# A change to a kernel

A Trainium2 kernel in raw Bass. Each change is traced through the code before it is run; then its result is given, and at the end why.

## The inputs

From the reference program:

~~~python
kernel_name = 'mk_vit_tower_d1_tok_img1024_r4_26cbeb'
~~~

The reference program's inputs, by name, type and shape:

~~~text
x: float32 [32, 3, 112, 112]
L0_tok_W: float32 [256, 768]
L0_tok_b: float32 [256]
L0_attn_w_attn: float32 [256, 768]
L0_attn_w_proj: float32 [256, 256]
L0_attn_lambda_q1: float32 [8]
L0_attn_lambda_q2: float32 [8]
L0_attn_lambda_k1: float32 [8]
L0_attn_lambda_k2: float32 [8]
L0_attn_gamma: float32 [16]
L0_ffn_Wg: float32 [16, 256]
L0_ffn_We_gate: float32 [16, 128, 256]
L0_ffn_We_up: float32 [16, 128, 256]
L0_ffn_We_down: float32 [16, 256, 128]
L0_ffn_Ws_gate: float32 [512, 256]
L0_ffn_Ws_up: float32 [512, 256]
L0_ffn_Ws_down: float32 [256, 512]
L0_ffn_Wsg: float32 [1, 256]
~~~

## The kernel

This version passes the check below. Parts that the changes do not touch are left out, as marked.

~~~python
from contextlib import ExitStack
import concourse.bass as bass
from concourse import mybir
F32 = mybir.dt.float32
F32R = mybir.dt.float32r
BF16 = mybir.dt.bfloat16
I32 = mybir.dt.int32
U32 = mybir.dt.uint32
ALU = mybir.AluOpType
ACT = mybir.ActivationFunctionType
AX = mybir.AxisListType
IMAGES, S, D, PIX = 32, 49, 256, 768
TOK = IMAGES * S
TT = 2 * S
NT = TOK // TT
WTP = 3
KP = PIX // 128
KD = D // 128
HP = 8
VW = 34
VN = 64
SLOT = 64
PARTS = 6
QPART = (0, 0, 1, 1, 0, 2)
KPART = (0, 1, 0, 1, 2, 0)
CHUNK = 4 * S
NCHUNK = TOK // CHUNK
E, TOPK, HID, SH_HID = 16, 2, 128, 512
BLK = 128
BX = 8
NBLK = (TOK * TOPK + E * (BLK - 1)) // BLK
ROW = D + 1
PADROW = 1 << 20
SH = 8 * S
NSH = TOK // SH
SB = SH_HID // 128
EGU = E * KD * 2 * HID
WE = EGU + E * D
SGU = SB * KD * 2 * HID
WSH = SGU + SB * D
STG = 1024
YG = 2
EPS = 1e-5
LAMBDA_INIT = 0.8 - 0.6
BIG = -1e30
C_ID = 0
C_UP = C_ID + 128
C_ONE = C_UP + 128
C_SEL = C_ONE + 128
C_MASK = C_SEL + 128
C_RESET = C_MASK + S
C_IOTA = C_RESET + E * NT
C_BLK = C_IOTA + E
C_TOK = C_BLK + NBLK
C_END = C_TOK + TOPK * NT
# ... lines 56 to 70 left out
def build(nc, xt, wt, tb, wa, wp, gam, lam, wg, we, wsh, cst, out):
    ctx = ExitStack()
    with ctx:
        V, A, T, G, SP = nc.vector, nc.scalar, nc.tensor, nc.gpsimd, nc.sync
        def sem(name):
            return ctx.enter_context(nc.semaphore(name))
        def bc(ap, shape):
            return ap.broadcast_to(shape)
        slots_x = nc.dram_tensor("slots_x", (NBLK * BLK, ROW), F32, kind="Internal").ap()
        picked = nc.dram_tensor("picked", (TOPK * TOK, D), F32, kind="Internal").ap()
        floor = (nc.sbuf_base + 31) // 32 * 32
        ceiling = nc.sbuf_usable_end // 32 * 32
        class Zone:
            def __init__(self, start, end):
                self.at, self.end = start, end
            def take(self, name, shape, dt=F32):
                size = 2 if dt == BF16 else 4
                for n in shape[1:]:
                    size *= n
                t = nc.alloc_sbuf_tensor_at(name, shape, dt, offset=self.at)
                self.at += (size + 31) // 32 * 32
                assert self.at <= self.end, (name, self.at - self.end)
                return t
# ... lines 94 to 107 left out
        woff = keep("woff", [1, NBLK // BX + 1, 2 * BX], I32)
        one_bf = keep("one_bf", [128, 128], BF16)
        up_bf = keep("up_bf", [128, 128], BF16)
        shared = Zone(kept.at, ceiling)
# ... lines 112 to 165 left out
        PT = [ea(f"PT{n}", [TT, 4, 128]) for n in range(2)]
        rz = ea("rz", [128, 2, 8])
        on = ea("on", [128, 2, 8, 16])
# ... lines 169 to 190 left out
        h2T = ea("h2T", [128, KD, TT])
        late = Zone(shared.at, ceiling)
        la = late.take
        we_h = la("we_h", [128, EGU], F32R)
        we_raw = Zone(late.at, ceiling).take("we_raw", [128, EGU])
        we_l = la("we_l", [128, EGU], F32R)
        we_d = la("we_d", [128, E * D])
        sgl = la("sgl", [128, SH])
        hs = la("hs", [128, SH])
        hs_h = [la(f"hs_h{n}", [128, SB, SH], F32R) for n in range(2)]
# ... lines 201 to 216 left out
        eid = ma("eid", [1, NBLK // BX, BX])
# ... lines 218 to 221 left out
        ez1 = ma("ez1", [TT, NT])
        bx = [la(f"bx{n}", [BLK, ROW]) for n in range(BX)]
        ba = Zone(kept.at, shared.at).take
        bxT_h = [ba(f"bxT_h{n}", [128, KD, BLK], F32R) for n in range(4)]
        bxT_l = [ba(f"bxT_l{n}", [128, KD, BLK], F32R) for n in range(4)]
        bsg = [ba(f"bsg{n}", [BLK, HID]) for n in range(2)]
        bh = [ba(f"bh{n}", [BLK, HID]) for n in range(2)]
        bhT = [ba(f"bhT{n}", [HID, BLK]) for n in range(2)]
        by = [ba(f"by{n}", [BLK, D]) for n in range(4)]
        yt = [ba(f"yt{n}", [TT, TOPK, YG, D]) for n in range(NT // YG)]
        bank = [ctx.enter_context(nc.psum_tensor(f"bank{n}", [128, 512], F32)) for n in range(4)]
        pair = ctx.enter_context(nc.psum_tensor("pair", [128, 2, 512], F32))
        bank += [pair[:, n, :] for n in range(2)]
        bank += [ctx.enter_context(nc.psum_tensor(f"bank{n}", [128, 512], F32)) for n in (6, 7)]
# ... lines 236 to 243 left out
        padded, ids_made = sem("padded"), sem("ids_made")
# ... lines 245 to 256 left out
        scored, maxed, centred, turned, exped, weighed = (
            sem(n) for n in ("scored", "maxed", "centred", "turned", "exped", "weighed"))
# ... lines 259 to 271 left out
        gate_diff, slots_known, eids_known, weights_known, routing = (
            sem(n) for n in ("gate_diff", "slots_known", "eids_known", "weights_known", "routing"))
        chosen = sem("chosen")
        counted, e_exp = sem("counted"), sem("e_exp")
        scattered, ids_moved = sem("scattered"), sem("ids_moved")
        wsh_in, we_in = sem("wsh_in"), [sem(f"we_in{n}") for n in range(WE // STG)]
        wsh_hi, wsh_lo, w_hi, w_lo = (sem(n) for n in ("wsh_hi", "wsh_lo", "w_hi", "w_lo"))
        sh_g, sh_u, sh_silu, sh_h, sh_hi, sh_lo, sh_y, sh_acc = (
            sem(n) for n in ("sh_g", "sh_u", "sh_silu", "sh_h", "sh_hi", "sh_lo", "sh_y", "sh_acc"))
        bx_in = [sem(f"bx_in{n}") for n in range(BX)]
        b_turned, b_hi, b_lo, b_gu, b_silu, b_h, b_hturned, b_hT, b_y, b_ykept = (
            sem("b_" + n) for n in ("turned", "hi", "lo", "gu", "silu", "h", "hturned", "hT", "y", "ykept"))
        by_out = [sem(f"by_out{n}") for n in range(4)]
        y_in = [sem(f"y_in{n}") for n in range(NT // YG)]
        part_sum, fin_done, fin_out = sem("part_sum"), sem("fin_done"), sem("fin_out")
        def need(eng, s, value):
            if isinstance(value, int) and value <= 0:
                return
            eng.wait_ge(s, value)
        NW, NG, NS = WE // STG, EGU // STG, WSH // STG
        DOWN_LAG = 5
        NU = NSH * SB
        assert NU == NT and NG * 2 == NU
        def pipeline(eng, steps, count, mod, lead, lag, peel, begin=None):
            def turn(b, q):
                if begin and q == 0:
                    begin(b)
                for ahead, step in steps:
                    if isinstance(b, int) and not 0 <= b + ahead < count:
                        continue
                    step(b + ahead, (q + ahead) % mod)
            for b in range(-lead, peel):
                turn(b, b % mod)
            with eng.Fori(peel // mod, count // mod - 1) as t:
                for q in range(mod):
                    turn(mod * t + q, q)
            for b in range(count - mod, count + lag):
                turn(b, b % mod)
        def embedding(eng, steps):
            pipeline(eng, steps, NT, 2, 1, 3, 4)
        def blocks(eng, steps, begin=None):
            pipeline(eng, steps, NBLK, BX, 2, 2, BX, begin)
        def shared_expert(eng, gate_up, down, split=None):
            for u in range(NU + DOWN_LAG):
                if u < NU:
                    gate_up(u // SB, u % SB, u)
                    if split and u % 2 == 0:
                        split(u // 2)
                if u >= DOWN_LAG:
                    down(u - DOWN_LAG)
        POSTS = (("N", -3),), (("A", -2),), (("P", -2),), (("n", -2), ("G", -3), ("R", -1)), \
            (("N", -2),), (("A", -1),), (("P", -1),), (("n", -1), ("G", -2), ("R", 0))
        LAST_POSTS = (("N", -3),), (("A", -2),), (("P", -2),), (("R", -1), ("n", -2), ("G", -3)), \
            (("N", -2), ("A", -1)), (("P", -1),), (("n", -1), ("G", -2)), (("N", -1), ("G", -1))
        def attention(eng, *steps):
            def half(c, k, cc, last):
                for kind, *lag, step in steps:
                    if kind == "half":
# ... lines 330 to 342 left out
            def chunk(c, cc):
                for k in range(8):
                    half(c, k, cc, isinstance(c, int) and c >= NCHUNK - 1)
# ... lines 346 to 354 left out
        def _(sp):
            def row(value):
                return value if isinstance(value, int) else sp.snap(value)
            def load_x(i, b):
                r = row(i * 128)
                need(sp, x_lo, i - 1)
                need(sp, x_hi, i - 1)
                sp.dma_start(xr[b][:].rearrange("p k t -> p (k t)"), xt[bass.ds(r, 128), :]).then_inc(x_in[b], 16)
# ... lines 363 to 379 left out
            def load_vx(n, c):
                tile = row(2 * c + n // 2)
                free = row(8 * c - 6 + 2 * n)
                sp.wait_ge(v_kept, NT)
                need(sp, weighed, free)
                r = 49 * (n % 2)
                for j in range(2):
                    sp.dma_start(vx[n][49 * j:49 * j + 49, j, 0:HP * VW],
                                 vst[r:r + 49, bass.ds(tile, 1), :, :].rearrange("p a b c -> p (a b c)")).then_inc(vx_in[n], 16)
# ... lines 389 to 402 left out
            for n in range(4):
                load_vx(n, 0)
            def chunk(c, cc, last=False):
                if not last:
                    stack(c + 1, 1 - cc)
                for p in range(2):
                    if not last:
                        load_vx(2 * p, c + 1)
                        load_vx(2 * p + 1, c + 1)
# ... lines 412 to 419 left out
            sp.wait_ge(h2T_lo, NT)
            sp.wait_ge(padded, 16 * NT // 2)
            for n in range(NW):
                to = we_raw[:, n * STG:(n + 1) * STG] if n < NG else we_d[:, (n - NG) * STG:(n - NG + 1) * STG]
                sp.dma_start(to, we[:, n * STG:(n + 1) * STG]).then_inc(we_in[n], 16)
            def load_block(b):
                if b >= BX:
                    sp.wait_ge(by_out[b % 4], 16 * ((b - BX) // 4 + 1))
                sp.dma_start(bx[b % BX][:], slots_x[b * BLK:(b + 1) * BLK, :]).then_inc(bx_in[b % BX], 16)
            sp.wait_ge(eids_known, 3)
            sp.wait_ge(weights_known, 2)
            sp.wait_ge(scattered, 16 * TOPK * NT)
            for b in range(NBLK):
                load_block(b)
            for q in range(4):
                sp.wait_ge(by_out[q], 16 * NBLK // 4)
            for g in range(NT // YG):
                for k in range(TOPK):
                    row0 = k * TOK + g * YG * TT
                    sp.dma_start(yt[g][:, k], picked[row0:row0 + YG * TT, :].rearrange("(t p) d -> p t d", t=YG)).then_inc(y_in[g], 16)
            for g in range(NT // YG):
                sp.wait_ge(fin_done, YG * (g + 1))
                sp.dma_start(out[g * YG * TT:(g + 1) * YG * TT, :].rearrange("(t p) d -> p t d", t=YG),
                             h[:, g * YG:(g + 1) * YG, :]).then_inc(fin_out, 16)
            sp.wait_ge(fin_out, 16 * NT // YG)
        @block.gpsimd
        def _(pool):
            def split_lo(i, b):
                pool.wait_ge(x_hi, i + 1)
                need(pool, embedded, i - 1)
                G.tensor_tensor(x_l[b][:], xr[b][:], x_h[b][:].bitcast(F32), ALU.subtract).then_inc(x_lo, 1)
            split_lo(0, 0)
            split_lo(1, 1)
# ... lines 453 to 455 left out
            G.memset(pad[:, 0:D], 0.0).then_inc(pool_init, 1)
            G.memset(pad[:].bitcast(U32)[:, D:ROW], PADROW).then_inc(pool_init, 1)
            G.memset(three[:], 3.0).then_inc(pool_init, 1)
            G.memset(woff[:], 0).then_inc(pool_init, 1)
# ... lines 460 to 481 left out
            def norm_pair(t):
                G.dma_start(padx[bass.ds(t, 1)].rearrange("a p r d -> (a p) r d"), pad[:].unsqueeze(1).broadcast_to([128, 5, ROW])).then_inc(padded, 16)
                norm_tile(2 * t, 0)
                norm_tile(2 * t + 1, 1)
            for n in range(NS):
                pool.wait_ge(wsh_hi, n + 1)
                cols = slice(n * STG, (n + 1) * STG)
                G.tensor_tensor(wsh_l[:, cols], wsh_raw[:, cols], wsh_h[:, cols].bitcast(F32), ALU.subtract).then_inc(wsh_lo, 1)
            norm_pair(0)
            with pool.Fori(1, NT // 2) as t:
                norm_pair(t)
            pool.wait_ge(slots_known, 1)
            pool.wait_ge(padded, 16 * NT // 2)
            pool.wait_ge(ids_made, 2)
            for k in range(TOPK):
                if k == 1:
                    pool.wait_ge(scattered, 16 * NT)
                    G.tensor_copy(hn2x[:].bitcast(U32)[:, :, D], ids[:, 1, :]).then_inc(ids_moved, 1)
                    pool.wait_ge(ids_moved, 1)
                for i in range(NT):
                    G.indirect_dma_start(out=slots_x, out_offset=bass.IndirectOffsetOnAxis(ap=slot_u[:, k, i:i + 1], axis=0),
                                         in_=hn2x[:, i, :], in_offset=None).then_inc(scattered, 16)
            for b in range(NBLK):
                pool.wait_ge(b_ykept, b + 1)
                pool.wait_ge(bx_in[b % BX], 16 * (b // BX + 1))
                G.indirect_dma_start(out=picked, out_offset=bass.IndirectOffsetOnAxis(ap=bx[b % BX][:].bitcast(U32)[:, D:ROW], axis=0),
                                     in_=by[b % 4][:], in_offset=None, bounds_check=TOPK * TOK - 1, oob_is_err=False).then_inc(by_out[b % 4], 16)
        @block.scalar
        def _(act):
            A.preload_act_table_set("natural_log_exp_and_others")
            for n in range(WTP):
                k = slice(n * KP // WTP, (n + 1) * KP // WTP)
                if n == 0:
                    act.wait_ge(x_in[0], 16)
                    A.activation(x_h[0][:], xr[0][:], ACT.Copy).then_inc(x_hi, 1)
                act.wait_ge(wt_in[n], 16)
                A.activation(wt_h[:, k], wraw[:].rearrange("p (k n) -> p k n", k=KP)[:, k], ACT.Copy).then_inc(wt_hi, 1)
            def split_x(i, b):
                if isinstance(i, int) and i == 0:
                    return
                act.wait_ge(x_in[b], 8 * i + 16 - 8 * b)
                need(act, embedded, i - 1)
                A.activation(x_h[b][:], xr[b][:], ACT.Copy).then_inc(x_hi, 1)
            def split_wa(i, b):
                if isinstance(i, int) and i == 2:
                    act.wait_ge(wa_in, 16)
                    A.activation(wa_h[:], war[:], ACT.Copy).then_inc(wa_hi, 1)
            def guess(i, b):
                act.wait_ge(h_var, i + 1)
                A.activation(ln1[b][:], ve1[b][:], ACT.Ln).then_inc(h_ln, 1)
                act.wait_ge(h_ln, i + 1)
                need(act, h_newton, 3 * i - 3)
                A.activation(y1[b][:], ln1[b][:], ACT.Exp, scale=-0.5).then_inc(h_guess, 1)
            def keep_hT(i, b):
                act.wait_ge(hn_turned, i + 1)
                A.activation(hT_h[:, :, bass.ds(i * TT, TT)],
                             bank[4 + b][:, 0:KD * TT].rearrange("p (k t) -> p k t", k=KD), ACT.Copy).then_inc(hT_hi, 1)
            def part_0(c, m, cc):
                act.wait_ge(qk_made, 4 * c + m + 1)
                need(act, stacked[1 - cc], 192 * (c + cc))
                A.activation(parts[:, m, 0, :], bank[6 + m % 2][:, 0:CHUNK], ACT.Copy,
                             scale=0.125 if m < 2 else 1.0).then_inc(part0, 1)
            def part_1(c, m, cc):
                act.wait_ge(rest1, 4 * c + m + 1)
                A.activation(parts[:, m, 1, :], rest[m % 2][:], ACT.Copy).then_inc(part1, 1)
            def first_qk(m):
                def step(i, b):
                    if isinstance(i, int) and i == NT - 1:
                        for n in (m, m + 1):
                            part_0(0, n, 0)
                            part_1(0, n, 0)
                return step
# ... lines 554 to 566 left out
            def exp_half(c, k, cc):
                u, b = 8 * c + k, k % 2
                act.wait_ge(turned, u + 1)
                need(act, weighed, u - 1)
                A.activation(PT[b][:].rearrange("p a t -> p (a t)"), bank[2 + b][0:TT, :], ACT.Exp).then_inc(exped, 1)
            def post(what, tile, b, c, k):
# ... lines 573 to 589 left out
                elif what == "N":
                    act.wait_ge(hn2_turned, tile + 1)
                    need(act, h2T_lo, tile)
                    need(act, gated, tile)
                    A.activation(h2T[:].rearrange("p k t -> p (k t)"), bank[6 + b][:, 0:KD * TT], ACT.Copy).then_inc(h2T_done, 1)
                    A.activation(hn2x[:, bass.ds(tile, 1), 0:D].rearrange("p a n -> p (a n)"), hn2w[b][:], ACT.Copy).then_inc(hn2_kept, 1)
                    act.wait_ge(h2T_done, tile + 1)
                    A.activation(hn2T_h[:, :, bass.ds(tile * TT, TT)], h2T[:], ACT.Copy).then_inc(h2T_hi, 1)
                elif what == "G":
                    act.wait_ge(gated, tile + 1)
                    A.activation(logits[:, bass.ds(tile, 1), :].rearrange("p a n -> p (a n)"),
                                 bank[7 - b][0:TT, 0:E + 1], ACT.Copy).then_inc(logit_done, 1)
            attention(act, ("qk", 0, part_0), ("half", 1, exp_half), ("qk", 0, part_1), ("post", post))
            act.wait_ge(gate_diff, 1)
            A.activation(ed[:], dl[:], ACT.Exp).then_inc(e_exp, 1)
            A.activation(ez[:], logits[:, :, E], ACT.Exp, scale=-1.0).then_inc(e_exp, 1)
            def split_expert(n):
                act.wait_ge(we_in[n], 16)
                A.activation(we_h[:, n * STG:(n + 1) * STG], we_raw[:, n * STG:(n + 1) * STG], ACT.Copy).then_inc(w_hi, 1)
            def shared_gate_up(c, b, u):
                act.wait_ge(sh_g, u + 1)
                need(act, sh_h, u)
                A.activation(sgl[:], bank[(2 * b) % 4][:, 0:SH], ACT.Silu).then_inc(sh_silu, 1)
                act.wait_ge(sh_h, u + 1)
                need(act, sh_y, 4 * (c - 1))
                A.activation(hs_h[c % 2][:, b, :], hs[:], ACT.Copy).then_inc(sh_hi, 1)
            shared_expert(act, shared_gate_up, lambda t: None, split_expert)
            def block_hi(b, q):
                act.wait_ge(b_turned, b + 1)
                need(act, b_gu, b - 3)
                A.activation(bxT_h[q % 4][:].rearrange("p k t -> p (k t)"), bank[q % 2][:, 0:D], ACT.Copy).then_inc(b_hi, 1)
            def block_silu(b, q):
                par = q % 2
                act.wait_ge(b_gu, b + 1)
                need(act, b_h, b - 1)
                A.activation(bsg[par][:], bank[2 + par][:, 0:HID], ACT.Silu).then_inc(b_silu, 1)
            def block_hT(b, q):
                par = q % 2
                act.wait_ge(b_hturned, b + 1)
                need(act, b_y, b - 1)
                A.activation(bhT[par][:], bank[4 + par][:, 0:BLK], ACT.Copy).then_inc(b_hT, 1)
            blocks(act, [(2, block_hi), (0, block_silu), (-1, block_hT)])
        @block.vector
        def _(dve):
            for n in range(WTP):
                k = slice(n * KP // WTP, (n + 1) * KP // WTP)
                dve.wait_ge(wt_hi, n + 1)
                V.tensor_tensor(wt_l[:, k], wraw[:].rearrange("p (k n) -> p k n", k=KP)[:, k],
                                wt_h[:, k].bitcast(F32), ALU.subtract).then_inc(wt_lo, 1)
            dve.wait_ge(small_in, 64)
            def h_of(i):
                return h[:, bass.ds(i, 1), :].rearrange("p a n -> p (a n)")
            def embed_out(i, b):
                dve.wait_ge(embedded, i + 1)
                V.tensor_tensor(h_of(i), bank[6 + b][0:TT, 0:D], bias[:], ALU.add).then_inc(h_done, 1)
            def stats(i, b):
                dve.wait_ge(small_in, 64)
                dve.wait_ge(h_done, i + 1)
                V.bn_stats(st1[b][:], h_of(i)).then_inc(h_stats, 1)
            def aggregate(i, b):
                dve.wait_ge(small_in, 64)
                dve.wait_ge(h_stats, i + 1)
                V.bn_aggr(mv1[b][:], st1[b][:]).then_inc(h_aggr, 1)
            def variance(i, b):
                dve.wait_ge(h_aggr, i + 1)
                V.tensor_scalar(ve1[b][:], mv1[b][:, 1:2], EPS, None, ALU.add).then_inc(h_var, 1)
            def newton_a(i, b):
                dve.wait_ge(h_guess, i + 1)
                V.scalar_tensor_tensor(yx1[b][:], y1[b][:], ve1[b][:], y1[b][:], ALU.mult, ALU.mult).then_inc(h_newton, 1)
            def newton_b(i, b):
                dve.wait_ge(h_newton, 3 * i + 1)
                V.tensor_scalar(yn1[b][:], yx1[b][:], -0.5, 1.5, ALU.mult, ALU.add).then_inc(h_newton, 1)
            def newton_c(i, b):
                dve.wait_ge(h_newton, 3 * i + 2)
                V.tensor_tensor(rs1[b][:], y1[b][:], yn1[b][:], ALU.mult).then_inc(h_newton, 1)
            def norm(i, b):
                dve.wait_ge(h_newton, 3 * i + 3)
                need(dve, hn_turned, i - 1)
                V.tensor_scalar(hn[b][:], h_of(i), mv1[b][:, 0:1], rs1[b][:], ALU.subtract, ALU.mult).then_inc(hn_done, 1)
            def keep_lo(i, b):
                dve.wait_ge(hT_hi, i + 1)
                V.tensor_tensor(hT_l[:, :, bass.ds(i * TT, TT)],
                                bank[4 + b][:, 0:KD * TT].rearrange("p (k t) -> p k t", k=KD),
                                hT_h[:, :, bass.ds(i * TT, TT)].bitcast(F32), ALU.subtract).then_inc(hT_lo, 1)
            def split_wa(i, b):
                if isinstance(i, int) and i == 2:
                    dve.wait_ge(wa_hi, 1)
                    V.tensor_tensor(wa_l[:], war[:], wa_h[:].bitcast(F32), ALU.subtract).then_inc(wa_lo, 1)
            def qk_rest(c, m, cc):
                dve.wait_ge(part0, 4 * c + m + 1)
                V.scalar_tensor_tensor(rest[m % 2][:], bank[6 + m % 2][:, 0:CHUNK], 0.125 if m < 2 else 1.0, parts[:, m, 0, :],
                                       ALU.mult, ALU.subtract).then_inc(rest1, 1)
            def part_2(c, m, cc):
                dve.wait_ge(part1, 4 * c + m + 1)
                V.tensor_tensor(parts[:, m, 2, :], rest[m % 2][:], parts[:, m, 1, :], ALU.subtract).then_inc(part2, 1)
            def first_qk(m):
                def step(i, b):
                    if isinstance(i, int) and i == NT - 1:
                        for n in (m, m + 1):
                            qk_rest(0, n, 0)
                            part_2(0, n, 0)
                return step
# ... lines 692 to 713 left out
            def halves(c, k):
                return 8 * c + k, k % 2, bank[k % 2][:, 0:8 * S].rearrange("p (m s) -> p m s", m=8)
            def row_max(c, k, cc):
                u, b, s3 = halves(c, k)
                dve.wait_ge(scored, u + 1)
                V.tensor_reduce(smax[b][:], s3, AX.X, ALU.max).then_inc(maxed, 1)
            def centre(c, k, cc):
                u, b, s3 = halves(c, k)
                dve.wait_ge(maxed, u + 1)
                need(dve, turned, u - 1)
                V.tensor_tensor(Sm[b][:].rearrange("p m (j s) -> p (m j) s", j=2), s3,
                                bc(smax[b][:].unsqueeze(2), [128, 8, S]), ALU.subtract).then_inc(centred, 1)
            both_halves = pair[:].rearrange("p b (m n) -> p b m n", n=VN)
            def row_sums(c, k, cc):
                if k % 2:
                    dve.wait_ge(weighed, 8 * c + k + 1)
                    V.reciprocal(rz[:], both_halves[:, :, :, 32]).then_inc(rz_done, 1)
            def normalise(c, k, cc):
                if k % 2:
                    dve.wait_ge(rz_done, 4 * c + k // 2 + 1)
                    for jj in range(2):
                        r = slice(SLOT * jj, SLOT * jj + SLOT)
                        V.tensor_tensor(on[r], both_halves[r, :, :, 16 * jj:16 * jj + 16],
                                        bc(rz[r].unsqueeze(3), [SLOT, 2, 8, 16]), ALU.mult).then_inc(on_done, 1)
            def difference(c, k, cc):
                if k % 2:
                    tile, tb_, img = 2 * c + k // 4, k // 4, k // 2 % 2
                    dve.wait_ge(on_done, 8 * c + 2 * (k // 2) + 2)
                    o4 = on[:].rearrange("p b (m j) d -> p (b m) j d", j=2)
                    need(dve, ao_done, tile - 1)
                    V.scalar_tensor_tensor(att[tb_][:, img], o4[:, :, 1, :], neglam[:, 0:1], o4[:, :, 0, :],
                                           ALU.mult, ALU.add).then_inc(att_done, 1)
# ... lines 746 to 782 left out
            def top2(i):
                dve.wait_ge(logit_done, i + 1)
                V.max(mx8[:, i, :], logits[:, i, 0:E]).then_inc(topped, 1)
                dve.wait_ge(topped, 2 * i + 1)
                V.max_index(ix8[:, i, :], mx8[:, i, :], logits[:, i, 0:E]).then_inc(topped, 1)
            def early_top2(c, k, cc):
                if isinstance(c, int) and c == NCHUNK - 2:
                    top2(k)
                elif isinstance(c, int) and c == NCHUNK - 1 and k >= 4:
                    top2(4 + k)
# ... lines 793 to 798 left out
            def link(ins):
                done[0] += 1
                ins.then_inc(routing, 1)
                dve.wait_ge(routing, done[0])
# ... lines 803 to 832 left out
            link(V.tensor_scalar(eid[:].rearrange("p a b -> p (a b)"), esum[:], float(E - 1), None, ALU.min))
            nq = NBLK // BX
            V.tensor_scalar(woff[:, 0:nq, 0:BX], eid[:], float(KD * 2 * HID), None, ALU.mult).then_inc(eids_known, 1)
            V.tensor_scalar(woff[:, 1:nq + 1, BX:BX + 2], eid[:, :, BX - 2:BX], float(D), None, ALU.mult).then_inc(eids_known, 1)
            V.tensor_scalar(woff[:, 0:nq, BX + 2:2 * BX], eid[:, :, 0:BX - 2], float(D), None, ALU.mult).then_inc(eids_known, 1)
            def split_expert(n):
                dve.wait_ge(w_hi, n + 1)
                V.tensor_tensor(we_l[:, n * STG:(n + 1) * STG], we_raw[:, n * STG:(n + 1) * STG], we_h[:, n * STG:(n + 1) * STG].bitcast(F32),
                                ALU.subtract).then_inc(w_lo, 1)
            dve.wait_ge(weights_known, 2)
            def shared_gate_up(c, b, u):
                dve.wait_ge(sh_silu, u + 1)
                dve.wait_ge(sh_u, u + 1)
                need(dve, sh_hi, u)
                need(dve, sh_lo, u)
                V.tensor_tensor(hs[:], sgl[:], bank[(2 * b + 1) % 4][:, 0:SH], ALU.mult).then_inc(sh_h, 1)
                dve.wait_ge(sh_hi, u + 1)
                need(dve, sh_y, 4 * (c - 1))
                V.tensor_tensor(hs_l[c % 2][:, b, :], hs[:], hs_h[c % 2][:, b, :].bitcast(F32), ALU.subtract).then_inc(sh_lo, 1)
            def shared_down(t):
                dve.wait_ge(sh_y, t + 1)
                V.scalar_tensor_tensor(h_of(t), bank[4 + t % 2][0:TT, 0:D], sig[:, t:t + 1], h_of(t),
                                       ALU.mult, ALU.add).then_inc(sh_acc, 1)
            shared_expert(dve, shared_gate_up, shared_down, split_expert)
            def block_lo(b, q):
                dve.wait_ge(b_hi, b + 1)
                V.tensor_tensor(bxT_l[q % 4][:].rearrange("p k t -> p (k t)"), bank[q % 2][:, 0:D],
                                bxT_h[q % 4][:].rearrange("p k t -> p (k t)").bitcast(F32), ALU.subtract).then_inc(b_lo, 1)
            def block_h(b, q):
                par = q % 2
                dve.wait_ge(b_silu, b + 1)
                need(dve, b_hturned, b - 1)
                V.tensor_tensor(bh[par][:], bsg[par][:], bank[2 + par][:, HID:2 * HID], ALU.mult).then_inc(b_h, 1)
            def block_keep(b, q):
                dve.wait_ge(b_y, b + 1)
                need(dve, by_out[q % 4], 4 * b - 4 * (q % 4))
                V.tensor_copy(by[q % 4][:], bank[6 + q % 2][:, 0:D]).then_inc(b_ykept, 1)
            blocks(dve, [(2, block_lo), (0, block_h), (-2, block_keep)])
            dve.wait_ge(sh_acc, NT)
            for t in range(NT):
                g, q = t // YG, t % YG
                dve.wait_ge(y_in[g], 32)
                V.scalar_tensor_tensor(h_of(t), yt[g][:, 0, q, :], w1[:, t:t + 1], h_of(t), ALU.mult, ALU.add).then_inc(part_sum, 1)
                dve.wait_ge(part_sum, t + 1)
                V.scalar_tensor_tensor(h_of(t), yt[g][:, 1, q, :], w2[:, t:t + 1], h_of(t), ALU.mult, ALU.add).then_inc(fin_done, 1)
        @block.tensor
        def _(pe):
            def product(out, pairs):
                n = 3 * len(pairs)
                for m, (lh, ll, rh, rl) in enumerate(pairs):
                    for q, (a, b) in enumerate(((lh, rh), (lh, rl), (ll, rh))):
                        last = T.matmul(out, a, b, start=(3 * m + q == 0), stop=(3 * m + q == n - 1))
                return last
            def embed(i, b):
                pe.wait_ge(x_lo, i + 1)
                need(pe, h_done, i - 1)
                for k in range(KP):
                    if isinstance(i, int) and i == 0 and k % (KP // WTP) == 0:
                        pe.wait_ge(wt_lo, k // (KP // WTP) + 1)
                    xh, xl, wh, wl = x_h[b][:, k, :], x_l[b][:, k, :], wt_h[:, k, :], wt_l[:, k, :]
                    for q, (lhs, rhs) in enumerate(((xh, wh), (xh, wl), (xl, wh))):
                        last = T.matmul(bank[6 + b][0:TT, 0:D], lhs, rhs, start=(k == 0 and q == 0), stop=(k == KP - 1 and q == 2))
                last.then_inc(embedded, 1)
            def turn_hn(i, b):
                pe.wait_ge(cst_in, 16)
                pe.wait_ge(hn_done, i + 1)
                need(pe, hT_lo, i - 1)
                for k in range(KD):
                    last = T.transpose(bank[4 + b][:, k * TT:(k + 1) * TT], hn[b][:, k * 128:(k + 1) * 128], ident[0:TT, 0:TT])
                last.then_inc(hn_turned, 1)
            def qk(c, m, cc):
                need(pe, rest1, 4 * c + m - 1)
                need(pe, (h2_done, h2T_done, aT_lo, h2_done)[m], 2 * c + (-4, -4, -3, -3)[m])
                tok = bass.ds(c * CHUNK, CHUNK)
                w = slice(m * 128, (m + 1) * 128)
                product(bank[6 + m % 2][:, 0:CHUNK], [(wa_h[:, k, w], wa_l[:, k, w], hT_h[:, k, tok], hT_l[:, k, tok])
                                                      for k in range(KD)]).then_inc(qk_made, 1)
            def first_qk(m):
                def step(i, b):
                    if isinstance(i, int) and i == NT - 1:
                        pe.wait_ge(wa_lo, 1)
                        pe.wait_ge(h_done, NT)
                        for n in (m, m + 1):
                            qk(0, n, 0)
                return step
# ... lines 918 to 941 left out
            def turn(c, k, cc):
                u, b = 8 * c + k, k % 2
                pe.wait_ge(centred, u + 1)
                need(pe, exped, u - 1)
                for m in range(4):
                    last = T.transpose(bank[2 + b][0:TT, m * 128:(m + 1) * 128], Sm[b][:, m, :], ident)
                last.then_inc(turned, 1)
# ... lines 949 to 991 left out
            T.matmul(bank[6][0:TT, 0:E * NT], up_bf[0:TT, 0:TT], rhs, start=True, stop=True)
            T.matmul(bank[7][0:TT, 0:E * NT], one_bf[0:TT, 0:TT], rhs, start=True, stop=True).then_inc(counted, 1)
            pe.wait_ge(wsh_lo, NS)
            def shared_gate_up(c, b, u):
                tok = slice(c * SH, (c + 1) * SH)
                for half_, (s_, free) in enumerate(((sh_g, sh_silu), (sh_u, sh_h))):
                    need(pe, free, u - 1)
                    cols = [slice((b * KD + k) * 2 * HID + half_ * HID, (b * KD + k) * 2 * HID + (half_ + 1) * HID) for k in range(KD)]
                    product(bank[(2 * b + half_) % 4][:, 0:SH], [(wsh_h[:, cols[k]], wsh_l[:, cols[k]], hn2T_h[:, k, tok], hn2T_l[:, k, tok])
                                                                 for k in range(KD)]).then_inc(s_, 1)
            def shared_down(t):
                c, tt = divmod(t, SB)
                rows = slice(tt * TT, (tt + 1) * TT)
                pe.wait_ge(sh_lo, SB * c + SB)
                need(pe, sh_acc, t - 1)
                product(bank[4 + t % 2][0:TT, 0:D], [(hs_h[c % 2][:, b, rows], hs_l[c % 2][:, b, rows],
                                                      wsh_h[:, SGU + b * D:SGU + (b + 1) * D], wsh_l[:, SGU + b * D:SGU + (b + 1) * D])
                                                     for b in range(SB)]).then_inc(sh_y, 1)
            shared_expert(pe, shared_gate_up, shared_down)
            pe.wait_ge(w_lo, NG)
            for n in range(NG, NW):
                pe.wait_ge(we_in[n], 16)
            pe.wait_ge(slots_known, 1)
            pe.wait_ge(eids_known, 3)
            pe.wait_ge(sh_silu, NU)
            pe.wait_ge(sh_h, NU)
            def block_turn(b, q):
                par = q % 2
                pe.wait_ge(bx_in[q], 2 * b + 16 - 2 * q)
                need(pe, b_lo, b - 1)
                for k in range(KD):
                    last = T.transpose(bank[par][:, k * BLK:(k + 1) * BLK], bx[q][:, k * 128:(k + 1) * 128], ident)
                last.then_inc(b_turned, 1)
            offsets = [T.alloc_register(f"offset{n}") for n in range(2 * BX)]
            at = [None] * (2 * BX)
            def expert_weights(b):
                T.load(offsets, woff[:].rearrange("p a n -> p (a n)")[0:1, bass.ds(2 * b, 2 * BX)])
                for n in range(2 * BX):
                    low, high = (0, (E - 1) * KD * 2 * HID) if n < BX else (0, (E - 1) * D)
                    at[n] = T.snap(offsets[n], min_val=low, max_val=high)
            def block_gu(b, q):
                par = q % 2
                e = at[q]
                pe.wait_ge(b_lo, b + 1)
                need(pe, b_h, b - 1)
                product(bank[2 + par][:, 0:2 * HID], [(bxT_h[q % 4][:, k, :], bxT_l[q % 4][:, k, :],
                                                       we_h[:, bass.ds(e + k * 2 * HID, 2 * HID)],
                                                       we_l[:, bass.ds(e + k * 2 * HID, 2 * HID)])
                                                      for k in range(KD)]).then_inc(b_gu, 1)
            def block_hturn(b, q):
                par = q % 2
                pe.wait_ge(b_h, b + 1)
                need(pe, b_hT, b - 1)
                if isinstance(b, int) and b < 2:
                    pe.wait_ge(sh_acc, NT - 1 + b)
                T.transpose(bank[4 + par][:, 0:BLK], bh[par][:], ident).then_inc(b_hturned, 1)
            def block_down(b, q):
                par = q % 2
                e = at[BX + (q + 2) % BX]
                pe.wait_ge(b_hT, b + 1)
                need(pe, b_ykept, b - 1)
                T.matmul(bank[6 + par][:, 0:D], bhT[par][:], we_d[:, bass.ds(e, D)], start=True, stop=True).then_inc(b_y, 1)
            blocks(pe, [(2, block_turn), (0, block_gu), (-1, block_hturn), (-2, block_down)], begin=expert_weights)
def kernel(**inputs):
    import numpy as np
    import concourse.bacc as bacc
    from concourse import mybir as mb
    from concourse.bass_utils import run_bass_kernel_spmd
    a = {k: np.asarray(v) for k, v in inputs.items()}
    P_, G_ = 16, 7
    x = a["x"].reshape(IMAGES, 3, G_, P_, G_, P_).transpose(1, 3, 5, 0, 2, 4).reshape(KP, 128, NT, TT)
    wq, wk, wv = (a["L0_attn_w_attn"][:, n * D:(n + 1) * D] for n in range(3))
    turned = [w.reshape(D, HP, 2, 2, 8).transpose(0, 2, 4, 1, 3).reshape(D, D) for w in (wq, wk)]
    wa = np.concatenate(turned + [wv], axis=1)
    gu = np.concatenate([a["L0_ffn_We_gate"], a["L0_ffn_We_up"]], axis=1)
    sgu = np.concatenate([a["L0_ffn_Ws_gate"].reshape(SB, HID, D), a["L0_ffn_Ws_up"].reshape(SB, HID, D)], axis=1)
    def gate_up(w):
        return w.reshape(w.shape[0], 2 * HID, KD, 128).transpose(3, 0, 2, 1).reshape(128, -1)
    arrays = {
        "xt": x.transpose(2, 1, 0, 3).reshape(NT * 128, KP * TT),
        "wt": a["L0_tok_W"].T.reshape(KP, 128, D).transpose(1, 0, 2).reshape(128, KP * D),
        "tb": a["L0_tok_b"].reshape(1, D),
        "wa": wa.reshape(KD, 128, 3 * D).transpose(1, 0, 2),
        "wp": a["L0_attn_w_proj"].reshape(HP, 2, 16, D).transpose(0, 2, 1, 3).reshape(128, 2, D),
        "gam": np.tile(a["L0_attn_gamma"], HP).reshape(128, 1),
        "lam": np.stack([a["L0_attn_lambda_" + n] for n in ("q1", "q2", "k1", "k2")]).reshape(1, 4, 8),
        "wg": np.concatenate([a["L0_ffn_Wg"], a["L0_ffn_Wsg"]]).T.reshape(KD, 128, E + 1).transpose(1, 0, 2),
        "we": np.concatenate([gate_up(gu), a["L0_ffn_We_down"].transpose(2, 0, 1).reshape(HID, -1)], axis=1),
        "wsh": np.concatenate([gate_up(sgu), a["L0_ffn_Ws_down"].reshape(D, SB, HID).transpose(2, 1, 0).reshape(HID, -1)], axis=1),
        "cst": constants(),
    }
    arrays = {k: np.ascontiguousarray(v) for k, v in arrays.items()}
    nc = bacc.Bacc("TRN2", target_bir_lowering=False, num_devices=1)
    aps = [nc.dram_tensor(k, v.shape, mb.dt.from_np(v.dtype), kind="ExternalInput").ap() for k, v in arrays.items()]
    aps.append(nc.dram_tensor("out", (TOK, D), F32, kind="ExternalOutput").ap())
    build(nc, *aps)
    r = run_bass_kernel_spmd(nc, [arrays], core_ids=[0])
    return np.asarray(r.results[0]["out"]).reshape(IMAGES, S, D)
~~~

## The check

Each version is built for the chip and then run in the instruction-level simulator with its race detector on. The run must end, and the outputs must be finite and agree with the reference within bounds. A version can fail by a data race, a semaphore race, a deadlock, NaN or inf, wrong values, a read of memory that it has not written, or a refusal by the build. The simulator fills memory that was never written with NaN and refuses most reads of bytes that still belong to an earlier tile.

## Change 1, to the kernel above

~~~diff
--- before.py
+++ after.py
@@ -191,10 +191,7 @@
         h2T = ea("h2T", [128, KD, TT])
         late = Zone(shared.at, ceiling)
         la = late.take
-        we_h = la("we_h", [128, EGU], F32R)
-        we_raw = Zone(late.at, ceiling).take("we_raw", [128, EGU])
-        we_l = la("we_l", [128, EGU], F32R)
-        we_d = la("we_d", [128, E * D])
+        we_sb = la("we_sb", [128, WE])
         sgl = la("sgl", [128, SH])
         hs = la("hs", [128, SH])
         hs_h = [la(f"hs_h{n}", [128, SB, SH], F32R) for n in range(2)]
@@ -222,8 +219,7 @@
         ez1 = ma("ez1", [TT, NT])
         bx = [la(f"bx{n}", [BLK, ROW]) for n in range(BX)]
         ba = Zone(kept.at, shared.at).take
-        bxT_h = [ba(f"bxT_h{n}", [128, KD, BLK], F32R) for n in range(4)]
-        bxT_l = [ba(f"bxT_l{n}", [128, KD, BLK], F32R) for n in range(4)]
+        bxT = [ba(f"bxT{n}", [128, KD, BLK]) for n in range(4)]
         bsg = [ba(f"bsg{n}", [BLK, HID]) for n in range(2)]
         bh = [ba(f"bh{n}", [BLK, HID]) for n in range(2)]
         bhT = [ba(f"bhT{n}", [HID, BLK]) for n in range(2)]
@@ -275,12 +271,12 @@
         counted, e_exp = sem("counted"), sem("e_exp")
         scattered, ids_moved = sem("scattered"), sem("ids_moved")
         wsh_in, we_in = sem("wsh_in"), [sem(f"we_in{n}") for n in range(WE // STG)]
-        wsh_hi, wsh_lo, w_hi, w_lo = (sem(n) for n in ("wsh_hi", "wsh_lo", "w_hi", "w_lo"))
+        wsh_hi, wsh_lo = sem("wsh_hi"), sem("wsh_lo")
         sh_g, sh_u, sh_silu, sh_h, sh_hi, sh_lo, sh_y, sh_acc = (
             sem(n) for n in ("sh_g", "sh_u", "sh_silu", "sh_h", "sh_hi", "sh_lo", "sh_y", "sh_acc"))
         bx_in = [sem(f"bx_in{n}") for n in range(BX)]
-        b_turned, b_hi, b_lo, b_gu, b_silu, b_h, b_hturned, b_hT, b_y, b_ykept = (
-            sem("b_" + n) for n in ("turned", "hi", "lo", "gu", "silu", "h", "hturned", "hT", "y", "ykept"))
+        b_turned, b_xT, b_gu, b_silu, b_h, b_hturned, b_hT, b_y, b_ykept = (
+            sem("b_" + n) for n in ("turned", "xT", "gu", "silu", "h", "hturned", "hT", "y", "ykept"))
         by_out = [sem(f"by_out{n}") for n in range(4)]
         y_in = [sem(f"y_in{n}") for n in range(NT // YG)]
         part_sum, fin_done, fin_out = sem("part_sum"), sem("fin_done"), sem("fin_out")
@@ -288,10 +284,10 @@
             if isinstance(value, int) and value <= 0:
                 return
             eng.wait_ge(s, value)
-        NW, NG, NS = WE // STG, EGU // STG, WSH // STG
+        NW, NS = WE // STG, WSH // STG
         DOWN_LAG = 5
         NU = NSH * SB
-        assert NU == NT and NG * 2 == NU
+        assert NU == NT
         def pipeline(eng, steps, count, mod, lead, lag, peel, begin=None):
             def turn(b, q):
                 if begin and q == 0:
@@ -311,12 +307,10 @@
             pipeline(eng, steps, NT, 2, 1, 3, 4)
         def blocks(eng, steps, begin=None):
             pipeline(eng, steps, NBLK, BX, 2, 2, BX, begin)
-        def shared_expert(eng, gate_up, down, split=None):
+        def shared_expert(eng, gate_up, down):
             for u in range(NU + DOWN_LAG):
                 if u < NU:
                     gate_up(u // SB, u % SB, u)
-                    if split and u % 2 == 0:
-                        split(u // 2)
                 if u >= DOWN_LAG:
                     down(u - DOWN_LAG)
         POSTS = (("N", -3),), (("A", -2),), (("P", -2),), (("n", -2), ("G", -3), ("R", -1)), \
@@ -420,8 +414,7 @@
             sp.wait_ge(h2T_lo, NT)
             sp.wait_ge(padded, 16 * NT // 2)
             for n in range(NW):
-                to = we_raw[:, n * STG:(n + 1) * STG] if n < NG else we_d[:, (n - NG) * STG:(n - NG + 1) * STG]
-                sp.dma_start(to, we[:, n * STG:(n + 1) * STG]).then_inc(we_in[n], 16)
+                sp.dma_start(we_sb[:, n * STG:(n + 1) * STG], we[:, n * STG:(n + 1) * STG]).then_inc(we_in[n], 16)
             def load_block(b):
                 if b >= BX:
                     sp.wait_ge(by_out[b % 4], 16 * ((b - BX) // 4 + 1))
@@ -603,9 +596,6 @@
             act.wait_ge(gate_diff, 1)
             A.activation(ed[:], dl[:], ACT.Exp).then_inc(e_exp, 1)
             A.activation(ez[:], logits[:, :, E], ACT.Exp, scale=-1.0).then_inc(e_exp, 1)
-            def split_expert(n):
-                act.wait_ge(we_in[n], 16)
-                A.activation(we_h[:, n * STG:(n + 1) * STG], we_raw[:, n * STG:(n + 1) * STG], ACT.Copy).then_inc(w_hi, 1)
             def shared_gate_up(c, b, u):
                 act.wait_ge(sh_g, u + 1)
                 need(act, sh_h, u)
@@ -613,11 +603,11 @@
                 act.wait_ge(sh_h, u + 1)
                 need(act, sh_y, 4 * (c - 1))
                 A.activation(hs_h[c % 2][:, b, :], hs[:], ACT.Copy).then_inc(sh_hi, 1)
-            shared_expert(act, shared_gate_up, lambda t: None, split_expert)
-            def block_hi(b, q):
+            shared_expert(act, shared_gate_up, lambda t: None)
+            def block_xT(b, q):
                 act.wait_ge(b_turned, b + 1)
                 need(act, b_gu, b - 3)
-                A.activation(bxT_h[q % 4][:].rearrange("p k t -> p (k t)"), bank[q % 2][:, 0:D], ACT.Copy).then_inc(b_hi, 1)
+                A.activation(bxT[q % 4][:].rearrange("p k t -> p (k t)"), bank[q % 2][:, 0:D], ACT.Copy).then_inc(b_xT, 1)
             def block_silu(b, q):
                 par = q % 2
                 act.wait_ge(b_gu, b + 1)
@@ -628,7 +618,7 @@
                 act.wait_ge(b_hturned, b + 1)
                 need(act, b_y, b - 1)
                 A.activation(bhT[par][:], bank[4 + par][:, 0:BLK], ACT.Copy).then_inc(b_hT, 1)
-            blocks(act, [(2, block_hi), (0, block_silu), (-1, block_hT)])
+            blocks(act, [(2, block_xT), (0, block_silu), (-1, block_hT)])
         @block.vector
         def _(dve):
             for n in range(WTP):
@@ -833,12 +823,8 @@
             link(V.tensor_scalar(eid[:].rearrange("p a b -> p (a b)"), esum[:], float(E - 1), None, ALU.min))
             nq = NBLK // BX
             V.tensor_scalar(woff[:, 0:nq, 0:BX], eid[:], float(KD * 2 * HID), None, ALU.mult).then_inc(eids_known, 1)
-            V.tensor_scalar(woff[:, 1:nq + 1, BX:BX + 2], eid[:, :, BX - 2:BX], float(D), None, ALU.mult).then_inc(eids_known, 1)
-            V.tensor_scalar(woff[:, 0:nq, BX + 2:2 * BX], eid[:, :, 0:BX - 2], float(D), None, ALU.mult).then_inc(eids_known, 1)
-            def split_expert(n):
-                dve.wait_ge(w_hi, n + 1)
-                V.tensor_tensor(we_l[:, n * STG:(n + 1) * STG], we_raw[:, n * STG:(n + 1) * STG], we_h[:, n * STG:(n + 1) * STG].bitcast(F32),
-                                ALU.subtract).then_inc(w_lo, 1)
+            V.tensor_scalar(woff[:, 1:nq + 1, BX:BX + 2], eid[:, :, BX - 2:BX], float(D), float(EGU), ALU.mult, ALU.add).then_inc(eids_known, 1)
+            V.tensor_scalar(woff[:, 0:nq, BX + 2:2 * BX], eid[:, :, 0:BX - 2], float(D), float(EGU), ALU.mult, ALU.add).then_inc(eids_known, 1)
             dve.wait_ge(weights_known, 2)
             def shared_gate_up(c, b, u):
                 dve.wait_ge(sh_silu, u + 1)
@@ -853,11 +839,7 @@
                 dve.wait_ge(sh_y, t + 1)
                 V.scalar_tensor_tensor(h_of(t), bank[4 + t % 2][0:TT, 0:D], sig[:, t:t + 1], h_of(t),
                                        ALU.mult, ALU.add).then_inc(sh_acc, 1)
-            shared_expert(dve, shared_gate_up, shared_down, split_expert)
-            def block_lo(b, q):
-                dve.wait_ge(b_hi, b + 1)
-                V.tensor_tensor(bxT_l[q % 4][:].rearrange("p k t -> p (k t)"), bank[q % 2][:, 0:D],
-                                bxT_h[q % 4][:].rearrange("p k t -> p (k t)").bitcast(F32), ALU.subtract).then_inc(b_lo, 1)
+            shared_expert(dve, shared_gate_up, shared_down)
             def block_h(b, q):
                 par = q % 2
                 dve.wait_ge(b_silu, b + 1)
@@ -867,7 +849,7 @@
                 dve.wait_ge(b_y, b + 1)
                 need(dve, by_out[q % 4], 4 * b - 4 * (q % 4))
                 V.tensor_copy(by[q % 4][:], bank[6 + q % 2][:, 0:D]).then_inc(b_ykept, 1)
-            blocks(dve, [(2, block_lo), (0, block_h), (-2, block_keep)])
+            blocks(dve, [(0, block_h), (-2, block_keep)])
             dve.wait_ge(sh_acc, NT)
             for t in range(NT):
                 g, q = t // YG, t % YG
@@ -1008,8 +990,7 @@
                                                       wsh_h[:, SGU + b * D:SGU + (b + 1) * D], wsh_l[:, SGU + b * D:SGU + (b + 1) * D])
                                                      for b in range(SB)]).then_inc(sh_y, 1)
             shared_expert(pe, shared_gate_up, shared_down)
-            pe.wait_ge(w_lo, NG)
-            for n in range(NG, NW):
+            for n in range(NW):
                 pe.wait_ge(we_in[n], 16)
             pe.wait_ge(slots_known, 1)
             pe.wait_ge(eids_known, 3)
@@ -1018,7 +999,7 @@
             def block_turn(b, q):
                 par = q % 2
                 pe.wait_ge(bx_in[q], 2 * b + 16 - 2 * q)
-                need(pe, b_lo, b - 1)
+                need(pe, b_xT, b - 1)
                 for k in range(KD):
                     last = T.transpose(bank[par][:, k * BLK:(k + 1) * BLK], bx[q][:, k * 128:(k + 1) * 128], ident)
                 last.then_inc(b_turned, 1)
@@ -1027,17 +1008,17 @@
             def expert_weights(b):
                 T.load(offsets, woff[:].rearrange("p a n -> p (a n)")[0:1, bass.ds(2 * b, 2 * BX)])
                 for n in range(2 * BX):
-                    low, high = (0, (E - 1) * KD * 2 * HID) if n < BX else (0, (E - 1) * D)
+                    low, high = (0, (E - 1) * KD * 2 * HID) if n < BX else (0, EGU + (E - 1) * D)
                     at[n] = T.snap(offsets[n], min_val=low, max_val=high)
             def block_gu(b, q):
                 par = q % 2
                 e = at[q]
-                pe.wait_ge(b_lo, b + 1)
+                pe.wait_ge(b_xT, b + 1)
                 need(pe, b_h, b - 1)
-                product(bank[2 + par][:, 0:2 * HID], [(bxT_h[q % 4][:, k, :], bxT_l[q % 4][:, k, :],
-                                                       we_h[:, bass.ds(e + k * 2 * HID, 2 * HID)],
-                                                       we_l[:, bass.ds(e + k * 2 * HID, 2 * HID)])
-                                                      for k in range(KD)]).then_inc(b_gu, 1)
+                for k in range(KD):
+                    last = T.matmul(bank[2 + par][:, 0:2 * HID], bxT[q % 4][:, k, :], we_sb[:, bass.ds(e + k * 2 * HID, 2 * HID)],
+                                    start=(k == 0), stop=(k == KD - 1))
+                last.then_inc(b_gu, 1)
             def block_hturn(b, q):
                 par = q % 2
                 pe.wait_ge(b_h, b + 1)
@@ -1050,7 +1031,7 @@
                 e = at[BX + (q + 2) % BX]
                 pe.wait_ge(b_hT, b + 1)
                 need(pe, b_ykept, b - 1)
-                T.matmul(bank[6 + par][:, 0:D], bhT[par][:], we_d[:, bass.ds(e, D)], start=True, stop=True).then_inc(b_y, 1)
+                T.matmul(bank[6 + par][:, 0:D], bhT[par][:], we_sb[:, bass.ds(e, D)], start=True, stop=True).then_inc(b_y, 1)
             blocks(pe, [(2, block_turn), (0, block_gu), (-1, block_hturn), (-2, block_down)], begin=expert_weights)
 def kernel(**inputs):
     import numpy as np
~~~

### Trace

1. The hunks, in order.
   - Zone `late`: `we_h`, `we_raw`/`we_l` and `we_d` become one F32 tile `we_sb` [128, WE]. Every later `la` tile moves down.
   - Zone `ba`: eight F32R tiles become four F32 `bxT`. `bsg`, `bh`, `bhT`, `by` and `yt` move down.
   - Semaphores: `w_hi`, `w_lo`, `b_hi` and `b_lo` go, and `b_xT` comes. `NG` and its assert go. `shared_expert` loses `split`.
   - SP: all `NW` pieces go to `we_sb`.
   - ACT: `split_expert` goes, and `block_hi` becomes `block_xT`.
   - DVE: `woff` down offsets gain `+EGU`. `split_expert` and `block_lo` go.
   - PE: waits on `we_in[0..NW-1]`, the `b_xT` waits, a new bound on the offsets, plain F32 matmuls into `bank[2 + par]`, and the down product from `we_sb`.

2. Sizes. EGU = 16·2·2·128 = 8192 and WE = 8192 + 4096 = 12288, which is 48 KiB a partition. The old layout used 32 + 32 + 16 = 80 KiB, because `we_raw` was laid over `we_l`. The `late` zone shrinks by 32 KiB. `bxT_l` was 4 tiles of 1 KiB, so `ba` shrinks by 4 KiB. Neither zone can run out of space.

3. Weight load. NW = 12288/1024 = 12. Piece n goes to columns 1024n to 1024n+1023 of `we_sb`, and the last ends at 12288. In `we` the gate/up part comes first and the down part from column 8192, as `kernel` concatenates them. Each piece has its own `we_in[n]` raised by 16, and PE waits `pe.wait_ge(we_in[n], 16)` for n = 0..11 before any block. Before, n = 0..7 were covered through `w_lo`. The direct wait now covers them: the Trainium skill (DMA: Bandwidth & Descriptors) states that a full 16 on a semaphore means all data landed. No two DMAs share one.

4. Does the DMA now land on earlier data still in use? The old DMA wrote bytes 32–80 KiB of the zone, and it now writes 0–48 KiB. The first 32 KiB used to be written by ACT after `e_exp`. The DMAs are behind `sp.wait_ge(h2T_lo, NT)` and `sp.wait_ge(padded, ...)`. `h2T_lo` = 16 requires the last tile's `h2T_hi`, which follows `hn2_turned` for tile 15. Tile 15 passed projection, so the attention of its chunk has been consumed. By `h2T_lo` alone, what can remain includes the last gate product, which reads `h2T`. That tile is the last printed `ea` allocation, after `PT`, `on` and others. The base of `ea` and lines 112–165 are left out, so the tiles in the first 32 KiB cannot be named. No printed line shows one that is read after `h2T_lo` reaches 16.

5. Moved tiles in `late`. `sgl` and `hs` take 1568 bytes each, and each `hs_h` takes 4·392·4 = 6272 bytes. They start at 48 KiB. With an equal pair `hs_l`, the four are 25088 bytes, so the group ends near 75.6 KiB. The old DMA wrote all of 32–80 KiB behind the same `h2T_lo` wait, so those bytes were already free at that point. Is `sgl` written later than that point? ACT writes it after `sh_g` ≥ 1. PE reaches that product only after the `counted` matmuls and `wsh_lo`, and it reads `hn2T_l` for its tokens. It also follows ACT's wait on `gate_diff`, which needs the gate results. Attention readers are past by then.

6. The `ma` tiles and `bx`. `eid` and `ez1` are allocated from `ma`, whose start is left out. The printed writers come after `attention` on DVE and ACT, and every `top2` waits `logit_done`, which waits `gated`. `early_top2` writes `mx8` and `ix8` inside attention. Their declaration is left out, so their zone is not known and no fault is established. `bx` is written only after `eids_known` 3, `weights_known` 2 and `scattered` in full, so routing scratch beneath it is finished.

7. Moved tiles in `ba`. These lie over `shared`, whose tiles feed the shared expert. `bxT` is first written after `b_turned` ≥ 1. PE issues that transpose after all shared products, and the Trainium skill (TensorE: Matmul & The Clock Gate) says matmuls start and complete in program order. `bsg` follows `b_gu`, `bh` follows `b_silu`, `bhT` follows `b_hturned`, `by` follows `b_y`, and `yt` follows `by_out`. A shift of 4 KiB meets the same condition: each write is later than every shared-expert read on PE.

8. Blocks, first trips. NBLK = (3136 + 2032)//128 = 40. At turn −2, PE transposes block 0 into `bank[0]`. ACT waits `b_turned` 1, copies to `bxT[0]`, and `b_xT` = 1. At turn −1 block 1 uses `bank[1]`, with `need(b_xT, 0)` skipped. At turn 0, `block_turn(2)` waits `b_xT` ≥ 1, so the read of `bank[0]` by ACT is complete. The removed `block_lo` was the only other reader. `block_gu(0)` waits `b_xT` ≥ 1.

9. Reuse of `bxT`. Block 4 goes to slot 0 and ACT waits `b_gu` ≥ 1, so block 0's matmuls are done. For block 39, slot 3 was read by block 35, and the wait is `b_gu` ≥ 36, exact. Deadlock question: at turn 37, ACT's `block_xT(39)` needs `b_gu` 36, while PE gave that at turn 35. Progress holds. PE's `block_turn(39)` needs `b_xT` 38, which ACT gives at its turn 35 (block 37), before `block_silu(35)`. No cycle appears.

10. Does DVE lose an ordering it needed? Its list is now `block_h` and `block_keep`. `block_h` waits `b_silu`, whose ACT instruction waits `b_gu`, so `bank[2 + par]` is written. ACT reads that bank before raising `b_silu`, and DVE reads it after. PE's next write there waits `b_h` ≥ b − 1. Bank collisions are ordered.

11. Bank handover from the shared expert. Blocks use banks 0–3 after `sh_silu` and `sh_h` reach NU = 16, and banks 4–5 after `sh_acc` 15 and 16. Removing `split_expert` changes none of these counts. NU = 4·4 = 16 = NT, so the remaining assert holds.

12. Offsets. The down columns are now eid·256 + 8192, at most 12032, exact in fp32 and fitting the I32 tile. The slice ends at 12288 = WE. Gate/up is at most 7680 + 256 + 256 = 8192. Turn q uses `at[BX + q]` for block b − 2: columns 8 and 9 of row t hold blocks 8t−2 and 8t−1, and the rest hold 8t to 8t+5. Row 0 columns 8, 9 and unused parts of row 5 are zeros from `G.memset(woff[:], 0)`. The range (0, 12032) admits zero, and turns 0 and 1 skip blocks −2 and −1. At b = 40 row 5 is loaded, and columns 8 and 9 serve blocks 38 and 39.

13. Operands. `bxT`, `we_sb` and `bhT` are all F32, and the output is 256 fp32 in one bank. Two matmuls with `start=(k == 0)` form one group. F32 keeps at least the precision of the three-term split, so values should agree. No printed line still names a removed tile or semaphore.

14. Weighing. The riskiest new access is the DMA into the first 32 KiB of `late`. It is closed as far as printed by `sp.wait_ge(h2T_lo, NT)`. The second is the unseen placement of scratch that moved down 32 KiB. No fault follows from the printed lines, so the forecast is that it passes. A data race over reused SBUF is the main residual.

Verdict before the run: it passes the check (chance of passing: 80 in 100).

### Result

The version failed with a data race.

~~~text
RaceCondition: Single-core race (core 0)
WRITE(hs_l1_168) without proper synchronization with prior op READ(pad_90) that updates padded to 128, but this WRITE only waited on padded >= 0. The prior op is SDMA packets on SWDGE queue 0 (qPoolDynamic) engines 0,1,2,3,4,5,6,7,8,9,10,11,12,13,14,15 (#7 on engine 0).
Prior Instruction I-868 :  PL DMACopy out=[dt.float32@slots_x_set:R[Pool_tmp_866][[257, 640], [1, 1], [1, 257]], R64[Pool_bcreg1_lo:Pool_bcreg1_hi]] in=[dt.float32@pad_90_set:[[257, 128], [0, 5], [1, 257]], R64[Pool_bcreg1_lo:Pool_bcreg1_hi]] queue=qPoolDynamic mode=Copy oob_is_err=True cce_op=AluOpType.bypass single_packet=False ant_dge_precooked=False  update:S[padded]+=16
Current Instruction I-3925 : DVE TensorTensor wait:S[sh_hi]>=5 out=[dt.float32r@hs_l1_168_set:[[1568, 128], [1, 392]]] in=[dt.float32@hs_164_set:[[392, 128], [1, 392]], dt.float32@hs_h1_166_set:[[1568, 128], [1, 392]]] op=AluOpType.subtract  update:S[sh_lo]++1
~~~

## Trying a fix

DVE writes `hs_l1` in `shared_gate_up` at u = 4 (`sh_hi` >= 5) while it has no ordering after the queue-0 DMAs of `norm_pair` that read `pad` and raise `padded` to 128. The change shrinks `late` by 32 KiB. With the likely equal `hs_l` pair, `hs_l1` now starts at 49152 + 3136 + 3·6272 = 71104 bytes, over `pad`. Formerly only the SP weight DMA wrote there, behind `padded` 16·NT//2 = 128. Dropping `split_expert` also removed the path from that wait through `we_in` and `w_hi` to ACT and DVE. Step 5 counted `h2T_lo` but not this DMA read. A repair can order the moved tiles' writers after `padded` 128. ACT writes `sgl` and `hs_h` in the same group, so both engines wait before `shared_expert`; the smaller layout stays.

~~~diff
--- before.py
+++ after.py
@@ -604,4 +604,5 @@
                 need(act, sh_y, 4 * (c - 1))
                 A.activation(hs_h[c % 2][:, b, :], hs[:], ACT.Copy).then_inc(sh_hi, 1)
+            act.wait_ge(padded, 16 * NT // 2)
             shared_expert(act, shared_gate_up, lambda t: None)
             def block_xT(b, q):
@@ -840,4 +841,5 @@
                 V.scalar_tensor_tensor(h_of(t), bank[4 + t % 2][0:TT, 0:D], sig[:, t:t + 1], h_of(t),
                                        ALU.mult, ALU.add).then_inc(sh_acc, 1)
+            dve.wait_ge(padded, 16 * NT // 2)
             shared_expert(dve, shared_gate_up, shared_down)
             def block_h(b, q):
~~~

All eight DMAs that read `pad` must have completed before either engine writes its shared-expert tiles. Pool issues the eighth at the head of `norm_pair(7)`, before the last norms that routing needs, so neither wait closes a cycle. The value 128 is the final count, and no space changes. The remaining risk is another overlap of `bx` or a later moved tile with left-out scratch that this early stop hid; the printed waits before those writes look sufficient. Chance of passing: 84 in 100.

The patched version passed the check.

The run confirms that ordering after `padded` 128 removes the race and that neither wait deadlocks; the patched version was not run on a chip. The layout and the removed split stay. The DVE wait covers the write reported. By the printed code one wait would do for it: DVE waits `sh_silu` before it writes `hs_l1`, and ACT raises `sh_silu` only after its own wait. The message gives the row of `hs_l1` as 1568 elements, which is 6272 bytes. Its place rests on left-out lines and is inferred; the numbers in `hs_164`, `hs_h1_166` and `hs_l1_168` fit it.

## Why change 1 failed

For a compute engine that overwrites the source of a DMA, a path from the DMA's full completion count orders the write after the read; the DMA's issue does not. The rule rests on the Trainium skill (DMA: Bandwidth & Descriptors).

Before the change, SP's `sp.wait_ge(padded, 16 * NT // 2)` stood ahead of every weight DMA, and `dve.wait_ge(w_hi, n + 1)` carried that order on to DVE.

A chip has the same hazard: a late DMA would put `hs_l1` values into padding rows and their `PADROW` ids. Early issue makes a hit unlikely; not run.

The trace in hindsight. Step 5 went wrong: "The old DMA wrote all of 32–80 KiB behind the same `h2T_lo` wait, so those bytes were already free at that point." That DMA also stood behind SP's wait for `padded`, and that wait is what freed `pad`. SP's wait does not hold back the new writers, ACT and DVE. "Attention readers are past by then" left out a DMA as a reader.

Step 10 asked whether DVE lost an ordering but looked only at the block steps. Step 11 checked `split_expert` only for counts. Following `w_hi` back through `we_in` to SP would have shown the lost path to `padded`.

The place of `pad` is not printed. Still, SP's `padded` wait directly before the weight DMAs pointed to `pad` under the old weight tiles, and step 5 had already placed the moved group in 48–75.6 KiB. Step 14 named the DMA into the first 32 KiB as riskiest; its second risk, scratch that moved down 32 KiB, came nearer.

To carry over. When a change removes a stage and moves tiles over reused SBUF, follow each removed wait back through every engine it passed through, and check that each new writer still has a path to the end of every use of the old tile; for a DMA that a compute engine must follow, its full completion count shows that end.
